# A change to a kernel

A Trainium2 kernel in raw Bass. Each change is traced through the code before it is run; then its result is given, and at the end why.

## The inputs

From the reference program:

~~~python
kernel_name = 'mk_cond_resid_d2_seqx_r8_5a005d'
~~~

The reference program's inputs, by name, type and shape:

~~~text
x: float32 [16, 128, 256]
cond_2048: float32 [16, 256]
L0_cond_W_ih: float32 [256, 768]
L0_cond_W_hh: float32 [256, 768]
L0_cond_b_ih: float32 [768]
L0_cond_b_hh: float32 [768]
L1_cond_ada_w: float32 [256, 1536]
L1_cond_ada_b: float32 [1536]
L1_cond_qkv_w: float32 [256, 6144]
L1_cond_qkv_b: float32 [6144]
L1_cond_out_w: float32 [2048, 256]
L1_cond_out_b: float32 [256]
L1_cond_ffn_w1: float32 [256, 1024]
L1_cond_ffn_b1: float32 [1024]
L1_cond_ffn_w2: float32 [1024, 256]
L1_cond_ffn_b2: float32 [256]
~~~

## The kernel

This version passes the check below. Parts that the changes do not touch are left out, as marked.

~~~python
import concourse.bass as bass
from concourse import mybir
from contextlib import ExitStack
import math
P = 128
B, T, D = 16, 128, 256
KD = D // P
GATES = 3 * D
GM = GATES // P
H, DH = 16, 128
INNER = H * DH
MLP = 4 * D
FM = MLP // P
ADA = 6 * D // P
QUAD = 4
NG = B // QUAD
N = QUAD * T
BS = 8
NBL = T // BS
GB = KD * B
assert BS * B == P
EPS = 1e-6
SCALE = DH ** -0.5
WCOLS = (3 * INNER * KD + H * D + KD * MLP + FM * D)
PB = 4
# ... lines 26 to 34 stand in the diff
B1 = BO + KD
B2 = B1 + FM
NB = B2 + KD
SH1, SC1, G1, SH2, SC2, G2 = (i * KD for i in range(6))
def build(nc, x, cols_in, gate_rows, W_ih, W_hh, ada_a, ada_r, ada_b, weights, out):
    f32, f16 = mybir.dt.float32, mybir.dt.float16
    ALU, ACT, AX = mybir.AluOpType, mybir.ActivationFunctionType, mybir.AxisListType
    ctx = ExitStack()
    with ctx:
        def sb(name, shape, dt=f32, scope=ctx):
            return scope.enter_context(nc.sbuf_tensor(name, shape, dt))
        def sem(name):
            return ctx.enter_context(nc.semaphore(name))
        ident = sb("ident", [P, P])
# ... lines 49 to 51 left out
        ada = sb("ada", [P, ADA, B])
        gbo = sb("gbo", [P, KD, B])
# ... lines 54 to 56 left out
        y_hi = sb("y_hi", [P, KD, B, T], f16)
        y_lo = sb("y_lo", [P, KD, B, T], f16)
# ... lines 59 to 96 left out
        xr2 = sb("xr2", [P, KD, B, T])
# ... lines 98 to 105 left out
        nat0 = sb("nat0", [P, QUAD, D])
        xn = sb("xn", [P, QUAD, D])
        yf = sb("yf", [P, QUAD, KD, T])
        qT_hi = sb("qT_hi", [P, N], f16)
        qT_lo = sb("qT_lo", [P, N], f16)
        kT_hi = sb("kT_hi", [P, N], f16)
        kT_lo = sb("kT_lo", [P, N], f16)
        v_hi = sb("v_hi", [P, 2, N], f16)
# ... lines 114 to 121 stand in the diff
        nmx = sb("nmx", [P, QUAD])
        den = sb("den", [P, QUAD])
        rden = sb("rden", [P, QUAD])
        gated = sb("gated", [P, KD, QUAD, T])
        hf = sb("hf", [P, 2, N])
        hid_hi = sb("hid_hi", [P, 2, N], f16)
        hid_lo = sb("hid_lo", [P, 2, N], f16)
        yT = sb("yT", [P, NG, QUAD, KD, T])
        bank = [ctx.enter_context(nc.psum_tensor(f"bank{i}", [P, 512], f32)) for i in range(8)]
        bT = small[:, 0:NB]
# ... lines 132 to 134 left out
        AT_O = KD * 3 * INNER
        AT_1 = AT_O + H * D
        AT_2 = AT_1 + KD * MLP
        wq_hi, wq_lo = (w[:, 0:AT_O].rearrange("p (k c) -> p k c", k=KD) for w in (w_hi, w_lo))
        wo_hi, wo_lo = (w[:, AT_O:AT_1] for w in (w_hi, w_lo))
        w1_hi, w1_lo = (w[:, AT_1:AT_2].rearrange("p (k c) -> p k c", k=KD) for w in (w_hi, w_lo))
        w2_hi, w2_lo = (w[:, AT_2:WCOLS].rearrange("p (m c) -> p m c", m=FM) for w in (w_hi, w_lo))
# ... lines 142 to 158 left out
        (ln_in, ln_ag, ln_p, ln_nat, ln_T, ln_st, ln_ve, ln_rstd, ln_xn, ln_B, ln_y, ln_hi, ln_lo) = sems(
            "ln_in ln_ag ln_p ln_nat ln_T ln_st ln_ve ln_rstd ln_xn ln_B ln_y ln_hi ln_lo")
# ... lines 161 to 164 left out
        (f_up, f_gelu, f_hi, f_lo, f_down, rest_a, rest_ok, f_out) = sems(
            "f_up f_gelu f_hi f_lo f_down rest_a rest_ok f_out")
        y_out = sem("y_out")
        block = ctx.enter_context(nc.Block())
        halves = (slice(0, GATES // 2), slice(GATES // 2, GATES))
        r_bank, z_bank, n_bank = (bank[0], bank[3]), (bank[1], bank[6]), (bank[2], bank[7])
        r_cols, z_cols = ([ps[:, 0:BS * GB].rearrange("p (t j) -> p t j", t=BS) for ps in pair]
                          for pair in (r_bank, z_bank))
        n_cols = [ps[:, :].rearrange("p (t j s) -> p t j s", t=BS, s=2) for ps in n_bank]
        row_ps, back_ps = bank[5][:, 0:D], bank[5][:, D:2 * D].rearrange("p (k c) -> p k c", k=KD)
# ... lines 175 to 182 stand in the diff
                sp.dma_start(x32[:, n % 4, :, :], x[n, :, :, :]).then_inc(x_in[n % 4], 16)
            def load_pieces(r):
                sp.dma_start(stage[:, r % 2, :], weights[:, r * PB * PC:(r + 1) * PB * PC]).then_inc(stage_in[r % 2], 16)
            sp.dma_start(grow[:, :], gate_rows).then_inc(grow_in, 16)
            sp.dma_start(small[:, :], cols_in).then_inc(small_in, 16)
# ... lines 188 to 190 left out
            sp.dma_start(adaw[:, :, :], ada_a).then_inc(adaw_in, 16)
            sp.dma_start(adab[:, :], ada_b[0:2 * D].unsqueeze(0).broadcast_to([P, 2 * D])).then_inc(adaw_in, 16)
            for r in range(NBL - 1):
                if r > 0:
                    sp.wait_ge(piece_lo, r * PB)
                load_pieces(r + 1)
                if r + 3 < NBL:
                    if r > 0:
                        sp.wait_ge(xr_ok, 2 * r)
# ... lines 200 to 208 stand in the diff
            sp.wait_ge(y_out, 16 * (NG - 1 + QUAD))
        @block.gpsimd
        def _(pool):
            nc.gpsimd.memset(ident[:, :], 0.0).then_inc(ident0, 1)
            pool.wait_ge(ident0, 1)
            nc.gpsimd.affine_select(out=ident[:, :], in_=ident[:, :], compare_op=ALU.not_equal, fill=1.0, base=0,
                                    pattern=[[-1, P]], channel_multiplier=1).then_inc(ident_ok, 1)
            pool.wait_ge(ident_ok, 1)
            nc.gpsimd.tensor_copy(ident16[:, :], ident[:, :]).then_inc(const_ok, 1)
            nc.gpsimd.memset(nhalf[:, :], -0.5).then_inc(const_ok, 1)
            add, sub, gtt = ALU.add, ALU.subtract, nc.gpsimd.tensor_tensor
# ... lines 220 to 249 left out
            rows_rstd(NBL - 1)
            pool.wait_ge(lb_lo, NBL)
            for j in (NBL * PB - 2, NBL * PB - 1):
# ... lines 253 to 272 stand in the diff
                        by_block(gb2[:, k, quad].unsqueeze(2).broadcast_to([P, QUAD, T])), add).then_inc(rest_a, 1)
                pool.wait_ge(rest_a, g * KD + KD)
# ... lines 275 to 287 stand in the diff
        @block.tensor
        def _(pe):
            def product(ps, w, a, start, stop):
                mm = nc.tensor.matmul
                mm(ps, w[0], a[0], start=start, stop=False, skip_group_check=True)
                mm(ps, w[1], a[0], start=False, stop=False, skip_group_check=True)
                return mm(ps, w[0], a[1], start=False, stop=stop, skip_group_check=True)
# ... lines 295 to 394 left out
            def first_head(which, t, start):
                w = slice(which * H * DH, which * H * DH + DH)
                ps = bank[which][:, :].rearrange("p (j t) -> p j t", j=QUAD)[:, :, t]
                for k in range(KD):
                    mm = product(ps, (wq_hi[:, k, w], wq_lo[:, k, w]), (y_hi[:, k, 0:QUAD, t], y_lo[:, k, 0:QUAD, t]),
                                 start and k == 0, k == KD - 1)
                return mm
            before, last = slice(0, T - BS), slice(T - BS, T)
# ... lines 403 to 408 left out
            def norm_rows(g):
                pe.wait_ge(ln_in, g + 1)
                pe.wait_ge(ln_y, g)
                for i in range(QUAD * KD):
                    j, k = i // KD, i % KD
                    at = (j % 2 * KD + k) * P
                    mm = nc.tensor.transpose(bank[6 + j // 2][:, at:at + P], tin[:, j, k, :], ident[:, :])
                mm.then_inc(ln_T, 1)
            def norm_back(g):
                pe.wait_ge(ln_xn, g + 1)
                for i in range(QUAD * KD):
                    j, k = i // KD, i % KD
# ... lines 421 to 563 stand in the diff
            for full, w, landed in ((wih32, W_ih, wih_in), (whh32, W_hh, whh_in)):
                for k in range(KD):
                    act.dma_start(full[:, k, :], w[:, k, :]).then_inc(landed[k], 16)
            def x_high(n):
                act.wait_ge(x_in[n % 4], (n // 4 + 1) * 16)
                nc.scalar.activation(xb_hi[:, n % 2, :, :], x32[:, n % 4, :, :], copy).then_inc(xt_hi, 1)
            def y_high(n):
                act.wait_ge(lb_B, n + 1)
                nc.scalar.activation(y_hi[:, :, :, n * BS:(n + 1) * BS],
                                     back_ps.rearrange("p k (b t) -> p k b t", b=B), copy).then_inc(lb_hi, 1)
# ... lines 574 to 590 left out
            for r in range(NBL):
                for s in range(BS):
# ... lines 593 to 603 left out
                        x_high(r + 2)
                    elif s in (2, 4, 6, 7):
                        piece_high(r * PB + (2, 4, 6, 7).index(s))
# ... lines 607 to 702 stand in the diff
            copy = nc.vector.tensor_copy
            nc.vector.memset(zz[:, :, :], 0.0)
            nc.vector.memset(zr[:, :, :], 0.0).then_inc(zero_ok, 1)
            nc.vector.memset(gpair[:, :], 0.0).then_inc(gpair0, 1)
            def spread(src, n):
                return src.unsqueeze(2).broadcast_to([P, n, B])
            dve.wait_ge(grow_in, 16)
            copy(ghi[:, :], grow[:, :]).then_inc(ghi_ok, 1)
# ... lines 711 to 776 left out
            for r in range(NBL):
                for s in range(BS):
# ... lines 779 to 810 left out
                    elif r == NBL - 1 and s == 5:
                        modulation_sums()
                    elif r == NBL - 1 and s == 7:
                        modulation_gates()
# ... lines 815 to 827 stand in the diff
                tt(part[:, 1, :], even_mean, odd_mean, ALU.subtract).then_inc(ln_ag, 1)
                tt(part[:, 2, :], even_m2, odd_m2, ALU.add).then_inc(ln_ag, 1)
                dve.wait_ge(ln_ag, g * 6 + 3)
                ts(mean[:, :], part[:, 0, :], 0.5, None, ALU.mult).then_inc(ln_ag, 1)
                stt(msq[:, :], part[:, 1, :], 0.25, part[:, 1, :], ALU.mult, ALU.mult).then_inc(ln_ag, 1)
                ts(mvar[:, :], part[:, 2, :], 1.0 / D, EPS, ALU.mult, ALU.add).then_inc(ln_ag, 1)
                dve.wait_ge(ln_ag, g * 6 + 6)
                tt(veps[:, :], msq[:, :], mvar[:, :], ALU.add).then_inc(ln_ve, 1)
            def norm_scale(g):
                dve.wait_ge(ln_rstd, g + 1)
                for j in range(QUAD):
# ... lines 839 to 945 stand in the diff
    from concourse.bass_utils import run_bass_kernel_spmd as _run
    a = {name: _np.asarray(v) for name, v in inputs.items()}
# ... lines 948 to 982 left out
~~~

## The check

Each version is built for the chip and then run in the instruction-level simulator with its race detector on. The run must end, and the outputs must be finite and agree with the reference within bounds. A version can fail by a data race, a semaphore race, a deadlock, NaN or inf, wrong values, a read of memory that it has not written, or a refusal by the build. The simulator fills memory that was never written with NaN and refuses most reads of bytes that still belong to an earlier tile.

## Change 1, to the kernel above

~~~diff
--- before.py
+++ after.py
@@ -26,9 +26,13 @@
 PC = WCOLS // (NBL * PB)
 assert PC * PB * NBL == WCOLS
 GK = 32 + 2 * GM
-NORM_END = 12
+HEADS = NG * H
 LAG = 3
-EARLY = 2
+TILES = NG * FM
+HALF = N // 2
+ROWS_AT, BACK_AT = 13, 18
+FORWARD, BACK = {5: 0, 6: 1}, {9: 0, 10: 1}
+HIGH = {13: 0, 14: 1}
 BI, BH, BA, BQ = 0, GM, 2 * GM, 2 * GM + ADA
 BV = BQ + 2 * H
 BO = BQ + 3 * H
@@ -114,8 +118,8 @@
         v_lo = sb("v_lo", [P, 2, N], f16)
         pT_hi = sb("pT_hi", [P, N], f16)
         pT_lo = sb("pT_lo", [P, N], f16)
-        aT_hi = sb("aT_hi", [P, N], f16)
-        aT_lo = sb("aT_lo", [P, N], f16)
+        aT_hi = sb("aT_hi", [P, 2, N], f16)
+        aT_lo = sb("aT_lo", [P, 2, N], f16)
         prob = sb("prob", [P, QUAD, T])
         pn = sb("pn", [P, 2, QUAD, T])
         mx = sb("mx", [P, QUAD])
@@ -175,8 +179,6 @@
         xr_v = xr[:, :, :, :].rearrange("p k n (b t) -> p k b n t", b=B)
         def by_block(ap):
             return ap.rearrange("p j (n t) -> p j n t", t=BS)
-        def cols(at, n):
-            return slice(at, at + n) if isinstance(at, int) else bass.ds(at, n)
         @block.sync
         def _(sp):
             def load_x(n):
@@ -200,9 +202,9 @@
                     load_x(r + 3)
                 if r == 2:
                     sp.dma_start(adar[:, :, :], ada_r).then_inc(rest_in, 16)
-            with sp.Fori(0, NG - 1) as g:
+            for g in range(NG - 1):
                 sp.wait_ge(f_out, g * QUAD + QUAD)
-                sp.dma_start(out[:, cols(g, 1), :, :, :], yT[:, cols(g, 1), :, :, :]).then_inc(y_out, 16)
+                sp.dma_start(out[:, g, :, :, :], yT[:, g, :, :, :]).then_inc(y_out, 16)
             for j in range(QUAD):
                 sp.wait_ge(f_out, (NG - 1) * QUAD + j + 1)
                 sp.dma_start(out[:, NG - 1, j, :, :], yT[:, NG - 1, j, :, :]).then_inc(y_out, 16)
@@ -253,20 +255,20 @@
                 piece_low(j, T)
             def norm_in(g):
                 pool.wait_ge(o_res, g + 1)
-                if not (isinstance(g, int) and g == 0):
+                if g > 0:
                     pool.wait_ge(ln_T, g)
                 nc.gpsimd.tensor_copy(tin[:, :, :, :].rearrange("p j k t -> p k j t"),
-                                      xr2[:, :, cols(g * QUAD, QUAD), :]).then_inc(ln_in, 1)
+                                      xr2[:, :, g * QUAD:(g + 1) * QUAD, :]).then_inc(ln_in, 1)
             def norm_rstd(g):
                 pool.wait_ge(ln_ve, g + 1)
                 gtt(rstd[:, :], veps[:, :], nhalf[:, 0:QUAD], ALU.pow).then_inc(ln_rstd, 1)
             def norm_low(g):
-                pool.wait_ge(ln_hi, g + 1)
-                quad = cols(g * QUAD, QUAD)
+                pool.wait_ge(ln_hi, 2 * g + 2)
+                quad = slice(g * QUAD, (g + 1) * QUAD)
                 gtt(y_lo[:, :, quad, :].rearrange("p k j t -> p j k t"), yf[:, :, :, :],
                     y_hi[:, :, quad, :].rearrange("p k j t -> p j k t"), sub).then_inc(ln_lo, 1)
             def sum_rest(g):
-                quad = cols(g * QUAD, QUAD)
+                quad = slice(g * QUAD, (g + 1) * QUAD)
                 pool.wait_ge(o_res, g + 1)
                 for k in range(KD):
                     gtt(xr_v[:, k, quad, :, :], xr_v[:, k, quad, :, :],
@@ -275,13 +277,12 @@
                 for k in range(KD):
                     op = gtt(xr_v[:, k, quad, :, :], xr_v[:, k, quad, :, :], by_block(xr2[:, k, quad, :]), add)
                 op.then_inc(rest_ok, 1)
-            norm_in(0)
-            with pool.Fori(0, NG - 1) as g:
+            for g in range(NG - 1):
+                norm_in(g)
                 sum_rest(g)
-            with pool.Fori(0, NG - 1) as g:
                 norm_rstd(g)
-                norm_in(g + 1)
                 norm_low(g)
+            norm_in(NG - 1)
             norm_rstd(NG - 1)
             norm_low(NG - 1)
             sum_rest(NG - 1)
@@ -421,143 +422,157 @@
                     at = (j % 2 * KD + k) * P
                     mm = nc.tensor.transpose(bank[6 + j // 2][:, at:at + P], xn[:, j, k * P:(k + 1) * P], ident[:, :])
                 mm.then_inc(ln_B, 1)
-            def norm_pair(back, pair):
+            def norm_pair(g, back, pair):
                 if back:
-                    pe.wait_ge(ln_xn, 1)
+                    pe.wait_ge(ln_xn, g + 1)
                 else:
-                    pe.wait_ge(ln_in, 1)
+                    pe.wait_ge(ln_in, g + 1)
                 for i in range(2 * KD):
                     j, k = 2 * pair + i // KD, i % KD
                     src = xn[:, j, k * P:(k + 1) * P] if back else tin[:, j, k, :]
                     mm = nc.tensor.transpose(bank[4][:, i * P:(i + 1) * P], src, ident[:, :])
                 mm.then_inc(ln_B if back and pair else ln_T if pair else ln_p, 1)
-            def project_out(g, head, first, last):
-                pe.wait_ge(a_l, g * H + (head + 1))
+            def project_out(d):
+                g, head = d // H, d % H
+                pe.wait_ge(a_l, d + 1)
+                if g > 0 and head == 0:
+                    pe.wait_ge(o_gated, g)
                 for k in range(KD):
-                    w = cols(head * D + k * P, P)
-                    mm = product(bank[6 + k][:, :], (wo_hi[:, w], wo_lo[:, w]), (aT_hi[:, :], aT_lo[:, :]),
-                                 first, last)
-                if last:
+                    w = slice(head * D + k * P, head * D + (k + 1) * P)
+                    mm = product(bank[6 + k][:, :], (wo_hi[:, w], wo_lo[:, w]), (aT_hi[:, d % 2, :], aT_lo[:, d % 2, :]),
+                                 head == 0, head == H - 1)
+                if head == H - 1:
                     mm.then_inc(o_mm, 1)
-            def up(g, m):
-                first = isinstance(g, int) and g == 0
-                quad = cols(g * QUAD, QUAD)
+            def turn(d):
+                pe.wait_ge(s_pn, d + 1)
+                for j in range(QUAD):
+                    mm = nc.tensor.transpose(bank[4][:, j * T:(j + 1) * T], pn[:, d % 2, j, :], ident[:, :])
+                mm.then_inc(p_T, 1)
+            def tall(d, which, free, ready):
+                g, head = d // H, d % H
+                if d == 0:
+                    mm = first_head(which, last, False)
+                else:
+                    pe.wait_ge(free, d)
+                    w = slice((which * H + head) * DH, (which * H + head + 1) * DH)
+                    for k in range(KD):
+                        mm = product(bank[which][:, :], (wq_hi[:, k, w], wq_lo[:, k, w]),
+                                     (y_hi[:, k, g * QUAD:(g + 1) * QUAD, :], y_lo[:, k, g * QUAD:(g + 1) * QUAD, :]),
+                                     k == 0, k == KD - 1)
+                mm.then_inc(ready, 1)
+            def queries(d):
+                tall(d, 0, q_l, q_mm)
+            def keys(d):
+                tall(d, 1, k_l, k_mm)
+            def values(d):
+                g, head = d // H, d % H
+                if d > 0:
+                    pe.wait_ge(v_l, d)
+                w = slice((2 * H + head) * DH, (2 * H + head + 1) * DH)
+                for j in range(QUAD):
+                    for k in range(KD):
+                        mm = product(bank[2][:, j * DH:(j + 1) * DH],
+                                     (y_hi[:, k, g * QUAD + j, :], y_lo[:, k, g * QUAD + j, :]),
+                                     (wq_hi[:, k, w], wq_lo[:, k, w]), j == 0 and k == 0, k == KD - 1)
+                mm.then_inc(v_mm, 1)
+            def scores(d):
+                pe.wait_ge(q_l, d + 1)
+                pe.wait_ge(k_l, d + 1)
+                if d > 0:
+                    pe.wait_ge(s_exp, d)
+                for j in range(QUAD):
+                    c = slice(j * T, (j + 1) * T)
+                    mm = product(bank[3][:, c], (qT_hi[:, c], qT_lo[:, c]), (kT_hi[:, c], kT_lo[:, c]),
+                                 j == 0, True)
+                mm.then_inc(s_mm, 1)
+            def attend(d):
+                pe.wait_ge(p_l, d + 1)
+                for j in range(QUAD):
+                    c = slice(j * T, (j + 1) * T)
+                    mm = product(bank[5][:, c], (v_hi[:, d % 2, c], v_lo[:, d % 2, c]), (pT_hi[:, c], pT_lo[:, c]),
+                                 j == 0, True)
+                mm.then_inc(a_mm, 1)
+            def up(t):
+                g, m = t // FM, t % FM
+                quad = slice(g * QUAD, (g + 1) * QUAD)
                 if m == 0:
                     pe.wait_ge(ln_lo, g + 1)
-                if not (first and m < 2):
-                    pe.wait_ge(f_gelu, g * FM + (m - 1))
+                if t > 1:
+                    pe.wait_ge(f_gelu, t - 1)
                 w = slice(m * P, (m + 1) * P)
                 for k in range(KD):
                     mm = product(bank[m % 2][:, :], (w1_hi[:, k, w], w1_lo[:, k, w]),
                                  (y_hi[:, k, quad, :], y_lo[:, k, quad, :]), k == 0, k == KD - 1)
                 mm.then_inc(f_up, 1)
-            def down(g, m):
-                pe.wait_ge(f_lo, g * FM + (m + 1))
-                if m == 0 and not (isinstance(g, int) and g == 0):
-                    pe.wait_ge(f_out, g * QUAD)
+            def down(t):
+                g, m = t // FM, t % FM
+                pe.wait_ge(f_lo, t + 1)
+                if m == 0 and g > 1:
+                    pe.wait_ge(f_out, (g - 1) * QUAD)
                 for k in range(KD):
-                    w, a = slice(k * P, (k + 1) * P), m % 2
-                    mm = product(bank[2 + k][:, :], (w2_hi[:, m, w], w2_lo[:, m, w]),
-                                 (hid_hi[:, a, :], hid_lo[:, a, :]), m == 0, m == FM - 1)
+                    w = slice(k * P, (k + 1) * P)
+                    mm = product(bank[2 + g % 2 * 2 + k][:, :], (w2_hi[:, m, w], w2_lo[:, m, w]),
+                                 (hid_hi[:, m % 2, :], hid_lo[:, m % 2, :]), m == 0, m == FM - 1)
                 mm.then_inc(f_down, 1)
-            def step(g, i, u, new=True, old=True, add=None, between=None, after=None):
-                done = g * H + i
-                some = not (isinstance(done, int) and done == 0)
-                quad = cols(g * QUAD, QUAD)
-                y = [(y_hi[:, k, quad, :], y_lo[:, k, quad, :]) for k in range(KD)]
-                if old:
-                    pe.wait_ge(s_pn, done - 1)
-                    for j in range(QUAD):
-                        mm = nc.tensor.transpose(bank[4][:, j * T:(j + 1) * T], pn[:, u, j, :], ident[:, :])
-                    mm.then_inc(p_T, 1)
-                if new:
-                    if some:
-                        pe.wait_ge(q_l, done)
-                    for k in range(KD if some else 0):
-                        w = cols(i * DH, DH)
-                        mm = product(bank[0][:, :], (wq_hi[:, k, w], wq_lo[:, k, w]), y[k], k == 0, k == KD - 1)
-                    (mm if some else first_head(0, last, False)).then_inc(q_mm, 1)
-                if add:
-                    project_out(*add)
-                if between:
-                    between[0](*between[1:])
-                if new:
-                    if some:
-                        pe.wait_ge(k_l, done)
-                    for k in range(KD if some else 0):
-                        w = cols((i + H) * DH, DH)
-                        mm = product(bank[1][:, :], (wq_hi[:, k, w], wq_lo[:, k, w]), y[k], k == 0, k == KD - 1)
-                    (mm if some else first_head(1, last, False)).then_inc(k_mm, 1)
-                if old:
-                    pe.wait_ge(p_l, done - 1)
-                    for j in range(QUAD):
-                        c = slice(j * T, (j + 1) * T)
-                        mm = product(bank[5][:, c], (v_hi[:, u, c], v_lo[:, u, c]), (pT_hi[:, c], pT_lo[:, c]),
-                                     j == 0, True)
-                    mm.then_inc(a_mm, 1)
-                if after:
-                    after[0](*after[1:])
-                if new:
-                    if some:
-                        pe.wait_ge(v_l, done)
-                    w = cols((i + 2 * H) * DH, DH)
-                    for j in range(QUAD):
-                        for k in range(KD):
-                            mm = product(bank[2][:, j * DH:(j + 1) * DH],
-                                         (y_hi[:, k, g * QUAD + j, :], y_lo[:, k, g * QUAD + j, :]),
-                                         (wq_hi[:, k, w], wq_lo[:, k, w]), j == 0 and k == 0, k == KD - 1)
-                    mm.then_inc(v_mm, 1)
-                    pe.wait_ge(q_l, done + 1)
-                    pe.wait_ge(k_l, done + 1)
-                    if some:
-                        pe.wait_ge(s_exp, done)
-                    for j in range(QUAD):
-                        c = slice(j * T, (j + 1) * T)
-                        mm = product(bank[3][:, c], (qT_hi[:, c], qT_lo[:, c]), (kT_hi[:, c], kT_lo[:, c]),
-                                     j == 0, True)
-                    mm.then_inc(s_mm, 1)
-            def middle(g):
-                last = isinstance(g, int)
-                for i in range(LAG, NORM_END if last else LAG + 1):
-                    if last and i > LAG:
-                        pe.wait_ge(ln_nat, sum(LAG + n < i for n in pair_steps))
-                    step(g, i, i % 2, add=(g, i - LAG, i == LAG, False),
-                         after=(norm_pair,) + pair_steps[i - LAG] if last and i - LAG in pair_steps else None)
-                with pe.Fori(NORM_END if last else LAG + 1, H - 1, 2) as i:
-                    for u in (0, 1):
-                        step(g, i + u, u, add=(g, i + (u - LAG), False, False))
-            pair_steps = {0: (False, 0), 1: (False, 1), 4: (True, 0), 5: (True, 1)}
-            for i in range(LAG):
-                if i == 1:
+            def last_down():
+                g, m = NG - 1, FM - 1
+                for j in range(QUAD):
+                    if j % 2 == 0:
+                        pe.wait_ge(f_lo, TILES + j // 2)
+                    c = slice(j * T, (j + 1) * T)
+                    for k in range(KD):
+                        w = slice(k * P, (k + 1) * P)
+                        mm = product(bank[2 + g % 2 * 2 + k][:, c], (w2_hi[:, m, w], w2_lo[:, m, w]),
+                                     (hid_hi[:, m % 2, c], hid_lo[:, m % 2, c]), False, True)
+                    mm.then_inc(f_down, 1)
+            for d in range(HEADS):
+                g, i = d // H, d % H
+                if d == 1:
                     pe.wait_ge(piece_lo, NBL * PB)
-                step(0, i, i % 2, old=i >= 2)
-            with pe.Fori(0, NG - 1) as g:
-                middle(g)
-                for i in range(LAG):
-                    step(g + 1, i, i % 2, add=(g, H - LAG + i, False, i == LAG - 1))
-                pe.wait_ge(o_gated, g + 1)
-            middle(NG - 1)
-            add = [(NG - 1, H - LAG + i, False, i == LAG - 1) for i in range(LAG)]
-            step(NG - 1, H, 0, new=False, add=add[0], between=(up, 0, 0))
-            step(NG - 1, H + 1, 1, new=False, add=add[1], between=(up, 0, 1), after=(down, 0, 0))
-            step(NG - 1, H + 2, 0, new=False, old=False, add=add[2])
-            def tiles_to_end(g, normalise):
-                for m in range(EARLY, FM):
-                    up(g, m)
-                    down(g, m - 1)
-                    if normalise and m == EARLY:
-                        pe.wait_ge(o_gated, NG)
-                        norm_rows(g + 1)
-                    if normalise and m == EARLY + 2:
-                        norm_back(g + 1)
-            with pe.Fori(0, NG - 1) as g:
-                tiles_to_end(g, True)
-                up(g + 1, 0)
-                down(g, FM - 1)
-                up(g + 1, 1)
-                down(g + 1, 0)
-            tiles_to_end(NG - 1, False)
-            down(NG - 1, FM - 1)
+                if g > 0 and i - 1 in FORWARD:
+                    pe.wait_ge(ln_nat, 4 * (g - 1) + FORWARD[i - 1] + 1)
+                if g > 0 and i - 1 in BACK:
+                    pe.wait_ge(ln_nat, 4 * (g - 1) + BACK[i - 1] + 3)
+                if d > 1:
+                    turn(d - 2)
+                if d == 0 or d > 2:
+                    queries(d)
+                if d >= LAG and not (g > 0 and i == LAG):
+                    project_out(d - LAG)
+                keys(d)
+                if d > 1:
+                    attend(d - 2)
+                if g > 0 and i in FORWARD:
+                    norm_pair(g - 1, False, FORWARD[i])
+                if g > 0 and i in BACK:
+                    norm_pair(g - 1, True, BACK[i])
+                values(d)
+                if d < 2:
+                    queries(d + 1)
+                scores(d)
+                if g > 0 and i == LAG:
+                    project_out(d - LAG)
+            turn(HEADS - 2)
+            up(0)
+            project_out(HEADS - 3)
+            attend(HEADS - 2)
+            turn(HEADS - 1)
+            up(1)
+            project_out(HEADS - 2)
+            attend(HEADS - 1)
+            down(0)
+            up(2)
+            project_out(HEADS - 1)
+            down(1)
+            for t in range(3, TILES):
+                up(t)
+                down(t - 1)
+                if t == ROWS_AT:
+                    pe.wait_ge(o_gated, NG)
+                    norm_rows(NG - 1)
+                elif t == BACK_AT:
+                    norm_back(NG - 1)
+            last_down()
         @block.scalar
         def _(act):
             copy, ident_f = ACT.Copy, ACT.Identity
@@ -607,96 +622,103 @@
                     elif s == 5 and r > 0:
                         y_high(r - 1)
             y_high(NBL - 1)
-            def norm_high(g):
+            def norm_high(g, half):
                 act.wait_ge(ln_y, g + 1)
-                nc.scalar.activation(y_hi[:, :, cols(g * QUAD, QUAD), :].rearrange("p k j t -> p j k t"),
-                                     yf[:, :, :, :], copy).then_inc(ln_hi, 1)
-            def gate_out(g):
+                two = slice(2 * half, 2 * half + 2)
+                b = slice(g * QUAD + 2 * half, g * QUAD + 2 * half + 2)
+                nc.scalar.activation(y_hi[:, :, b, :].rearrange("p k j t -> p j k t"), yf[:, two, :, :], copy
+                                     ).then_inc(ln_hi, 1)
+            def gate_out(g, k, seqs=range(QUAD)):
                 act.wait_ge(o_mm, g + 1)
-                for k in range(KD):
-                    for j in range(QUAD):
-                        b = g * QUAD + j
-                        op = nc.scalar.activation(gated[:, k, j, :], bank[6 + k][:, j * T:(j + 1) * T], ident_f,
-                                                  bias=gbo[:, k, cols(b, 1)], scale=ada[:, G1 + k, cols(b, 1)])
-                op.then_inc(o_gated, 1)
-            def norm_copy(pair):
-                act.wait_ge(*pair_ready[pair])
-                nc.scalar.activation(nat0[:, 2 * (pair % 2):2 * (pair % 2) + 2, :],
-                                     bank[4][:, :].rearrange("p (j d) -> p j d", j=2), copy).then_inc(ln_nat, 1)
-            pair_ready = [(ln_p, 1), (ln_T, 1), (ln_p, 2), (ln_B, 1)]
-            def feed_forward(g, m):
-                first = isinstance(g, int) and g == 0
-                act.wait_ge(f_up, g * FM + (m + 1))
-                if not (first and m < 2):
-                    act.wait_ge(f_lo, g * FM + (m - 1))
-                nc.scalar.activation(hf[:, m % 2, :], bank[m % 2][:, :], ACT.Gelu,
-                                     bias=bT[:, B1 + m:B1 + m + 1]).then_inc(f_gelu, 1)
-                act.wait_ge(f_gelu, g * FM + (m + 1))
-                if not (first and m < 2):
-                    act.wait_ge(f_down, g * FM + (m - 1))
-                nc.scalar.activation(hid_hi[:, m % 2, :], hf[:, m % 2, :], copy).then_inc(f_hi, 1)
-            def step(g, i, u, new=True, soft=True, old=None, gated_group=None, between=None, after=None):
-                done = g * H + i
-                if old is not None:
-                    act.wait_ge(p_T, done - 1)
-                    nc.scalar.activation(pT_hi[:, :], bank[4][:, :], copy).then_inc(p_h, 1)
-                if soft:
-                    act.wait_ge(s_nm, done)
-                    if not (isinstance(done, int) and done == 1):
-                        act.wait_ge(s_pn, done - 1)
-                    for j in range(QUAD):
-                        op = nc.scalar.activation(prob[:, j, :], bank[3][:, j * T:(j + 1) * T], ACT.Exp,
-                                                  bias=nmx[:, j:j + 1], scale=SCALE, accum_out=den[:, j:j + 1])
-                    op.then_inc(s_exp, 1)
-                if new:
-                    act.wait_ge(q_mm, done + 1)
-                    if soft:
-                        act.wait_ge(s_mm, done)
-                    nc.scalar.activation(qT_hi[:, :], bank[0][:, :], ident_f,
-                                         bias=bT[:, cols(i + BQ, 1)]).then_inc(q_h, 1)
-                    act.wait_ge(k_mm, done + 1)
-                    nc.scalar.activation(kT_hi[:, :], bank[1][:, :], ident_f,
-                                         bias=bT[:, cols(i + BQ + H, 1)]).then_inc(k_h, 1)
-                if gated_group is not None:
-                    gate_out(gated_group)
-                if between:
-                    between[0](*between[1:])
-                if old is not None:
-                    act.wait_ge(a_mm, done - 1)
-                    nc.scalar.activation(aT_hi[:, :], bank[5][:, :], ident_f,
-                                         bias=bT[:, cols(old, 1)]).then_inc(a_h, 1)
-                if after:
-                    after[0](*after[1:])
-                if new:
-                    act.wait_ge(v_mm, done + 1)
-                    nc.scalar.activation(v_hi[:, u, :], bank[2][:, :], copy).then_inc(v_h, 1)
-            def middle(g):
-                last = isinstance(g, int)
-                for i in range(LAG, NORM_END if last else LAG + 1):
-                    step(g, i, i % 2, old=BV + i - 2, after=other[i - LAG] if last and i - LAG in other else None)
-                with act.Fori(NORM_END if last else LAG + 1, H - 1, 2) as i:
-                    for u in (0, 1):
-                        step(g, i + u, u, old=i + (BV + u - 2))
-            other = {0: (norm_copy, 0), 1: (norm_copy, 1), 4: (norm_copy, 2), 5: (norm_copy, 3), 8: (norm_high, 0)}
-            for i in range(LAG):
-                step(0, i, i % 2, soft=i >= 1, old=BV + i - 2 if i >= 2 else None)
-            with act.Fori(0, NG - 1) as g:
-                middle(g)
-                for i in range(LAG):
-                    step(g + 1, i, i % 2, old=BV + (i - 2) % H, gated_group=g if i == LAG - 1 else None)
-            middle(NG - 1)
-            step(NG - 1, H, 0, new=False, old=BV + H - 2, between=(feed_forward, 0, 0))
-            step(NG - 1, H + 1, 1, new=False, soft=False, old=BV + H - 1, between=(feed_forward, 0, 1))
-            gate_out(NG - 1)
-            with act.Fori(0, NG - 1) as g:
-                for m in range(EARLY, FM):
-                    feed_forward(g, m)
-                    if m == EARLY + 3:
-                        norm_high(g + 1)
-                for m in range(EARLY):
-                    feed_forward(g + 1, m)
-            for m in range(EARLY, FM):
-                feed_forward(NG - 1, m)
+                for j in seqs:
+                    b = g * QUAD + j
+                    op = nc.scalar.activation(gated[:, k, j, :], bank[6 + k][:, j * T:(j + 1) * T], ident_f,
+                                              bias=gbo[:, k, b:b + 1], scale=ada[:, G1 + k, b:b + 1])
+                if k == KD - 1 and seqs[-1] == QUAD - 1:
+                    op.then_inc(o_gated, 1)
+            def norm_copy(g, back, pair):
+                if pair == 0:
+                    act.wait_ge(ln_p, 2 * g + back + 1)
+                elif back:
+                    act.wait_ge(ln_B, g + 1)
+                else:
+                    act.wait_ge(ln_T, g + 1)
+                nc.scalar.activation(nat0[:, 2 * pair:2 * pair + 2, :], bank[4][:, :].rearrange("p (j d) -> p j d", j=2),
+                                     copy).then_inc(ln_nat, 1)
+            def prob_high(d):
+                act.wait_ge(p_T, d + 1)
+                nc.scalar.activation(pT_hi[:, :], bank[4][:, :], copy).then_inc(p_h, 1)
+            def softmax(d):
+                act.wait_ge(s_nm, d + 1)
+                if d > 0:
+                    act.wait_ge(s_pn, d)
+                for j in range(QUAD):
+                    op = nc.scalar.activation(prob[:, j, :], bank[3][:, j * T:(j + 1) * T], ACT.Exp,
+                                              bias=nmx[:, j:j + 1], scale=SCALE, accum_out=den[:, j:j + 1])
+                op.then_inc(s_exp, 1)
+            def query_high(d):
+                act.wait_ge(q_mm, d + 1)
+                if d > 0:
+                    act.wait_ge(s_mm, d)
+                nc.scalar.activation(qT_hi[:, :], bank[0][:, :], ident_f,
+                                     bias=bT[:, BQ + d % H:BQ + d % H + 1]).then_inc(q_h, 1)
+            def key_high(d):
+                act.wait_ge(k_mm, d + 1)
+                nc.scalar.activation(kT_hi[:, :], bank[1][:, :], ident_f,
+                                     bias=bT[:, BQ + H + d % H:BQ + H + d % H + 1]).then_inc(k_h, 1)
+            def value_high(d):
+                act.wait_ge(v_mm, d + 1)
+                nc.scalar.activation(v_hi[:, d % 2, :], bank[2][:, :], copy).then_inc(v_h, 1)
+            def attend_high(d):
+                act.wait_ge(a_mm, d + 1)
+                nc.scalar.activation(aT_hi[:, d % 2, :], bank[5][:, :], ident_f,
+                                     bias=bT[:, BV + d % H:BV + d % H + 1]).then_inc(a_h, 1)
+            def feed_forward(t, parts=(slice(0, N),)):
+                a = t % 2
+                act.wait_ge(f_up, t + 1)
+                if t > 1:
+                    act.wait_ge(f_lo, t - 1)
+                    act.wait_ge(f_down, t - 1)
+                for i, c in enumerate(parts):
+                    nc.scalar.activation(hf[:, a, c], bank[a][:, c], ACT.Gelu,
+                                         bias=bT[:, B1 + t % FM:B1 + t % FM + 1]).then_inc(f_gelu, 1)
+                    act.wait_ge(f_gelu, t + i + 1)
+                    nc.scalar.activation(hid_hi[:, a, c], hf[:, a, c], copy).then_inc(f_hi, 1)
+            for d in range(HEADS):
+                g, i = d // H, d % H
+                if d > 1:
+                    prob_high(d - 2)
+                if d > 0:
+                    softmax(d - 1)
+                query_high(d)
+                key_high(d)
+                if g > 0 and i == LAG - 1:
+                    gate_out(g - 1, 0)
+                if d > 1:
+                    attend_high(d - 2)
+                if g > 0 and i in FORWARD:
+                    norm_copy(g - 1, False, FORWARD[i])
+                if g > 0 and i in BACK:
+                    norm_copy(g - 1, True, BACK[i])
+                if g > 0 and i in HIGH:
+                    norm_high(g - 1, HIGH[i])
+                value_high(d)
+                if g > 0 and i == LAG - 1:
+                    gate_out(g - 1, 1)
+            prob_high(HEADS - 2)
+            softmax(HEADS - 1)
+            feed_forward(0)
+            attend_high(HEADS - 2)
+            prob_high(HEADS - 1)
+            feed_forward(1)
+            attend_high(HEADS - 1)
+            for t in range(2, TILES - 1):
+                feed_forward(t)
+                if 4 <= t < 8:
+                    gate_out(NG - 1, (t - 4) // 2, range(2 * (t % 2), 2 * (t % 2) + 2))
+                elif t in (BACK_AT + 3, BACK_AT + 4):
+                    norm_high(NG - 1, t - BACK_AT - 3)
+            feed_forward(TILES - 1, (slice(0, HALF), slice(HALF, N)))
         @block.vector
         def _(dve):
             tt, ts, stt = nc.vector.tensor_tensor, nc.vector.tensor_scalar, nc.vector.scalar_tensor_tensor
@@ -815,13 +837,15 @@
             for work in row_work.values():
                 work(NBL - 1)
             def rows(g, j):
-                return nat0[:, j, :] if isinstance(g, int) else bank[6 + j // 2][:, j % 2 * D:(j % 2 + 1) * D]
+                return nat0[:, j, :] if g < NG - 1 else bank[6 + j // 2][:, j % 2 * D:(j % 2 + 1) * D]
             def norm_stats(g):
-                if isinstance(g, int):
-                    dve.wait_ge(ln_nat, 2)
-                dve.wait_ge(ln_T, g + 1)
+                if g < NG - 1:
+                    dve.wait_ge(ln_nat, 4 * g + 2)
+                else:
+                    dve.wait_ge(ln_T, g + 1)
                 for j in range(QUAD):
                     nc.vector.bn_stats(st6[:, j, :], rows(g, j)).then_inc(ln_st, 1)
+            def norm_var(g):
                 dve.wait_ge(ln_st, g * QUAD + QUAD)
                 even_mean, even_m2, odd_mean, odd_m2 = (st6[:, :, i] for i in (1, 2, 4, 5))
                 tt(part[:, 0, :], even_mean, odd_mean, ALU.add).then_inc(ln_ag, 1)
@@ -839,107 +863,119 @@
                     op = ts(xn[:, j, :], rows(g, j), mean[:, j:j + 1], rstd[:, j:j + 1],
                             ALU.subtract, ALU.mult)
                 op.then_inc(ln_xn, 1)
-            def norm_modulate(g, seqs=range(QUAD)):
-                if isinstance(g, int):
-                    dve.wait_ge(ln_nat, 4)
+            def norm_modulate(g, seqs):
+                if g < NG - 1:
+                    dve.wait_ge(ln_nat, 4 * g + 4)
                 else:
+                    dve.wait_ge(ln_B, g + 1)
+                if g > 0:
                     dve.wait_ge(ln_lo, g)
-                dve.wait_ge(ln_B, g + 1)
                 for j in seqs:
                     for k in range(KD):
-                        b = cols(g * QUAD + j, 1)
-                        op = ts(yf[:, j, k, :], rows(g, j)[:, k * P:(k + 1) * P], ada[:, SC2 + k, b],
-                                ada[:, SH2 + k, b], ALU.mult, ALU.add)
+                        b = g * QUAD + j
+                        op = ts(yf[:, j, k, :], rows(g, j)[:, k * P:(k + 1) * P], ada[:, SC2 + k, b:b + 1],
+                                ada[:, SH2 + k, b:b + 1], ALU.mult, ALU.add)
                 if seqs[-1] == QUAD - 1:
                     op.then_inc(ln_y, 1)
-            def feed_forward(g, m):
-                dve.wait_ge(f_hi, g * FM + (m + 1))
-                tt(hid_lo[:, m % 2, :], hf[:, m % 2, :], hid_hi[:, m % 2, :], ALU.subtract).then_inc(f_lo, 1)
-            def step(g, i, u, new=True, soft=True, old=None, between=None, after=None):
-                done = g * H + i
-                if soft:
-                    dve.wait_ge(s_mm, done)
-                    nc.vector.reduce_max(mx[:, :], bank[3][:, :].rearrange("p (j s) -> p j s", j=QUAD),
-                                         AX.X).then_inc(s_mx, 1)
-                    dve.wait_ge(s_mx, done)
-                    nc.vector.tensor_scalar_mul(nmx[:, :], mx[:, :], -SCALE).then_inc(s_nm, 1)
-                    dve.wait_ge(v_h, done)
-                    tt(v_lo[:, 1 - u, :], bank[2][:, :], v_hi[:, 1 - u, :], ALU.subtract).then_inc(v_l, 1)
-                if old is not None:
-                    dve.wait_ge(p_h, done - 1)
-                    tt(pT_lo[:, :], bank[4][:, :], pT_hi[:, :], ALU.subtract).then_inc(p_l, 1)
-                if soft:
-                    dve.wait_ge(s_exp, done)
-                    nc.vector.reciprocal(rden[:, :], den[:, :]).then_inc(s_rd, 1)
-                    dve.wait_ge(s_rd, done)
-                    tt(pn[:, 1 - u, :, :], prob[:, :, :], rden[:, :].unsqueeze(2).broadcast_to([P, QUAD, T]),
-                       ALU.mult).then_inc(s_pn, 1)
-                if new:
-                    dve.wait_ge(q_h, done + 1)
-                    stt(qT_lo[:, :], bank[0][:, :], bT[:, cols(i + BQ, 1)], qT_hi[:, :], ALU.add,
-                        ALU.subtract).then_inc(q_l, 1)
-                    dve.wait_ge(k_h, done + 1)
-                    stt(kT_lo[:, :], bank[1][:, :], bT[:, cols(i + BQ + H, 1)], kT_hi[:, :], ALU.add,
-                        ALU.subtract).then_inc(k_l, 1)
-                if between:
-                    between[0](*between[1:])
-                if old is not None:
-                    dve.wait_ge(a_h, done - 1)
-                    stt(aT_lo[:, :], bank[5][:, :], bT[:, cols(old, 1)], aT_hi[:, :], ALU.add,
-                        ALU.subtract).then_inc(a_l, 1)
-                if after:
-                    after[0](*after[1:])
-            def middle(g):
-                last = isinstance(g, int)
-                for i in range(LAG, NORM_END if last else LAG + 1):
-                    step(g, i, i % 2, old=BV + i - 2, after=other[i - LAG] if last and i - LAG in other else None)
-                with dve.Fori(NORM_END if last else LAG + 1, H - 1, 2) as i:
-                    for u in (0, 1):
-                        step(g, i + u, u, old=i + (BV + u - 2))
+            def score_max(d):
+                dve.wait_ge(s_mm, d + 1)
+                nc.vector.reduce_max(mx[:, :], bank[3][:, :].rearrange("p (j s) -> p j s", j=QUAD),
+                                     AX.X).then_inc(s_mx, 1)
+                dve.wait_ge(s_mx, d + 1)
+                nc.vector.tensor_scalar_mul(nmx[:, :], mx[:, :], -SCALE).then_inc(s_nm, 1)
+            def value_low(d):
+                dve.wait_ge(v_h, d + 1)
+                tt(v_lo[:, d % 2, :], bank[2][:, :], v_hi[:, d % 2, :], ALU.subtract).then_inc(v_l, 1)
+            def prob_low(d):
+                dve.wait_ge(p_h, d + 1)
+                tt(pT_lo[:, :], bank[4][:, :], pT_hi[:, :], ALU.subtract).then_inc(p_l, 1)
+            def softmax(d):
+                dve.wait_ge(s_exp, d + 1)
+                nc.vector.reciprocal(rden[:, :], den[:, :]).then_inc(s_rd, 1)
+                dve.wait_ge(s_rd, d + 1)
+                tt(pn[:, d % 2, :, :], prob[:, :, :], rden[:, :].unsqueeze(2).broadcast_to([P, QUAD, T]),
+                   ALU.mult).then_inc(s_pn, 1)
+            def query_low(d):
+                dve.wait_ge(q_h, d + 1)
+                stt(qT_lo[:, :], bank[0][:, :], bT[:, BQ + d % H:BQ + d % H + 1], qT_hi[:, :], ALU.add,
+                    ALU.subtract).then_inc(q_l, 1)
+            def key_low(d):
+                dve.wait_ge(k_h, d + 1)
+                stt(kT_lo[:, :], bank[1][:, :], bT[:, BQ + H + d % H:BQ + H + d % H + 1], kT_hi[:, :], ALU.add,
+                    ALU.subtract).then_inc(k_l, 1)
+            def attend_low(d):
+                dve.wait_ge(a_h, d + 1)
+                stt(aT_lo[:, d % 2, :], bank[5][:, :], bT[:, BV + d % H:BV + d % H + 1], aT_hi[:, d % 2, :], ALU.add,
+                    ALU.subtract).then_inc(a_l, 1)
             def residual(g):
-                quad = cols(g * QUAD, QUAD)
+                quad = slice(g * QUAD, (g + 1) * QUAD)
                 dve.wait_ge(o_gated, g + 1)
                 for k in range(KD):
                     op = tt(by_block(xr2[:, k, quad, :]), by_block(gated[:, k, :, :]), xr_v[:, k, quad, :, :], ALU.add)
                 op.then_inc(o_res, 1)
-            other = {2: (norm_stats, 0), 3: (norm_scale, 0), 6: (norm_modulate, 0, (0, 1)),
-                     7: (norm_modulate, 0, (2, 3))}
-            for i in range(LAG):
-                step(0, i, i % 2, soft=i >= 1, old=BV + i - 2 if i >= 2 else None)
-            with dve.Fori(0, NG - 1) as g:
-                middle(g)
-                for i in range(LAG):
-                    step(g + 1, i, i % 2, old=BV + (i - 2) % H)
-                residual(g)
-            middle(NG - 1)
-            step(NG - 1, H, 0, new=False, old=BV + H - 2, between=(feed_forward, 0, 0))
-            step(NG - 1, H + 1, 1, new=False, soft=False, old=BV + H - 1, between=(feed_forward, 0, 1))
-            residual(NG - 1)
-            def sum_group(g):
-                dve.wait_ge(f_down, g * FM + FM)
+            def feed_forward(t, parts=(slice(0, N),)):
+                for i, c in enumerate(parts):
+                    dve.wait_ge(f_hi, t + i + 1)
+                    tt(hid_lo[:, t % 2, c], hf[:, t % 2, c], hid_hi[:, t % 2, c], ALU.subtract).then_inc(f_lo, 1)
+            def sum_group(g, seqs):
+                dve.wait_ge(f_down, (g + 1) * FM)
                 dve.wait_ge(rest_ok, g + 1)
-                for j in range(QUAD):
-                    b = cols(g * QUAD + j, 1)
+                for j in seqs:
+                    if g == NG - 1:
+                        dve.wait_ge(f_down, (g + 1) * FM + j)
+                    b = g * QUAD + j
                     for k in range(KD):
-                        op = stt(yT[:, cols(g, 1), j, k, :].rearrange("p g (n t) -> p g n t", t=BS),
-                                 by_block(bank[2 + k][:, j * T:(j + 1) * T].unsqueeze(1)), ada[:, G2 + k, b],
-                                 xr_v[:, k, b, :, :], ALU.mult, ALU.add)
+                        op = stt(yT[:, g, j, k, :].rearrange("p (n t) -> p n t", t=BS),
+                                 bank[2 + g % 2 * 2 + k][:, j * T:(j + 1) * T].rearrange("p (n t) -> p n t", t=BS),
+                                 ada[:, G2 + k, b:b + 1], xr_v[:, k, b, :, :], ALU.mult, ALU.add)
                     op.then_inc(f_out, 1)
-            with dve.Fori(0, NG - 1) as g:
-                for m in range(EARLY, FM):
-                    feed_forward(g, m)
-                    if m == EARLY:
-                        norm_stats(g + 1)
-                    elif m == EARLY + 1:
-                        norm_scale(g + 1)
-                    elif m == EARLY + 2:
-                        norm_modulate(g + 1)
-                sum_group(g)
-                for m in range(EARLY):
-                    feed_forward(g + 1, m)
-            for m in range(EARLY, FM):
-                feed_forward(NG - 1, m)
-            sum_group(NG - 1)
+            for d in range(HEADS):
+                g, i = d // H, d % H
+                if d > 0:
+                    score_max(d - 1)
+                    value_low(d - 1)
+                if d > 1:
+                    prob_low(d - 2)
+                if d > 0:
+                    softmax(d - 1)
+                query_low(d)
+                key_low(d)
+                if d > 1:
+                    attend_low(d - 2)
+                if g > 0 and i == LAG:
+                    residual(g - 1)
+                elif g > 0 and i == 7:
+                    norm_stats(g - 1)
+                    norm_var(g - 1)
+                elif g > 0 and i == 8:
+                    norm_scale(g - 1)
+                elif g > 0 and i in (11, 12):
+                    norm_modulate(g - 1, range(2 * (i - 11), 2 * (i - 11) + 2))
+            score_max(HEADS - 1)
+            value_low(HEADS - 1)
+            prob_low(HEADS - 2)
+            softmax(HEADS - 1)
+            feed_forward(0)
+            attend_low(HEADS - 2)
+            prob_low(HEADS - 1)
+            feed_forward(1)
+            attend_low(HEADS - 1)
+            for t in range(2, TILES - 1):
+                feed_forward(t)
+                if t >= FM and t % FM < 2:
+                    sum_group(t // FM - 1, range(2 * (t % FM), 2 * (t % FM) + 2))
+                elif t == FM + 2:
+                    residual(NG - 1)
+                elif t == ROWS_AT:
+                    norm_stats(NG - 1)
+                elif t == ROWS_AT + 1:
+                    norm_var(NG - 1)
+                elif t == ROWS_AT + 3:
+                    norm_scale(NG - 1)
+                if t in (BACK_AT + 1, BACK_AT + 2):
+                    norm_modulate(NG - 1, range(2 * (t - BACK_AT - 1), 2 * (t - BACK_AT - 1) + 2))
+            feed_forward(TILES - 1, (slice(0, HALF), slice(HALF, N)))
+            sum_group(NG - 1, range(QUAD))
 def kernel(**inputs):
     import numpy as _np
     import concourse.bacc as _bacc
~~~

### Trace

1. Inventory, in diff order.
- Constants: HEADS=64, TILES=32, HALF=256, ROWS_AT=13, BACK_AT=18, and the FORWARD/BACK/HIGH maps.
- `aT_hi/lo` gain a second slot.
- sync: the `Fori` over `out` is unrolled (`f_out`, `y_out`).
- Pool: the order for groups 0 to 2 becomes norm_in, sum_rest, norm_rstd, norm_low; `ln_hi` counts two per group.
- PE: heads are unrolled. Groups 0 to 2 are normalised through bank 4 during attention, `down` alternates banks 2,3 and 4,5, and `last_down` is split per sequence.
- ACT: the same unrolling, with split `gate_out`, `norm_high` and last `feed_forward`.
- DVE: the same, with `norm_var` separate and `sum_group` split and waiting per sequence at the end.

2. The `aT` slots. `attend_high(d)` writes slot d%2 after `act.wait_ge(a_mm, d + 1)`. The slot's earlier reader, `project_out(d-2)`, is issued on PE in step d+1, or after `scores` when that step has i==3 and g>0. `attend(d)` is issued in step d+2. The Trainium skill's tensor page says MATMULs start and complete in program order, so `a_mm` covers that reader.

3. Bank 5 at i==3, g>0 (d=19). Here `project_out(16)` moves behind `scores`, so its `a_l` wait no longer precedes `attend(17)`. Is bank 5 still being read for head 16? `attend(17)` waits `p_l` 18. `prob_low(17)` follows `attend_low(16)` on the VectorE strict FIFO, and `attend_low(16)` waited `a_h` 17. The moved block's cover is replaced by `p_l`.

4. Bank 4 as a normalisation buffer. At d=21, `norm_pair(0, False, 0)` follows `attend(19)`, which waited `p_l` 20, so `prob_low(19)` has left bank 4. `turn(20)` at d=22 waits `ln_nat` 4·0+0+1=1. Steps 23, 26 and 27 wait 2, 3 and 4. Group 1's values are 5 to 8. `ln_p` gets two increments per group: the copies wait 2g+1 and 2g+2. These all match.

5. `nat0` and `yf`. The back copies follow `ln_xn`, PE and `ln_p`/`ln_B`, so `norm_scale` has read `nat0`. `norm_modulate` reads at i=11,12 after `ln_nat` 4g+4. Its `yf` writes wait `ln_lo` g, and `norm_low` waited both halves by `pool.wait_ge(ln_hi, 2 * g + 2)`. ACT runs `norm_high` at i=13,14, after `ln_y`.

6. First heads. At d=0, PE does queries(0), keys(0), values(0), queries(1), scores(0). queries(1) reads weight columns up to 6144+256=6400, piece 19 or 20 of 320 columns. It runs before the `piece_lo` 64 wait. values(0) already read up to 10240+128, piece 32, in the earlier version at the same place; the guarding wait is among left-out lines. The new access lies in earlier pieces, so it adds no later requirement. Bank 0 reuse waits `q_l` 1, and query_high(1) waits `s_mm` 1. queries(2) waits `q_l` 2, which needs scores(0) and softmax(0). No cycle appears.

7. Output projection across groups. At d=18, project_out(15) raises `o_mm` to 1. ACT gates k=0 and then k=1, and `o_gated` becomes 1. PE waits for it in project_out(16) at d=19, after scores. ACT value_high(18) needs only values(18), already issued. residual(0) on DVE at i=3 follows. No cycle here.

8. Attention tail. up(0) and up(1) overwrite banks 0 and 1; scores(63) waited `q_l` and `k_l` 64. attend(62) waits `p_l` 63, turn(63) follows it, and project_out(62) waits `a_l` 63 before attend(63). down(0) into banks 2,3 waits `f_lo` 1, which comes after value_low(63) and softmax(63). project_out(63) waits `a_l` 64 before anything writes bank 5 again.

9. Feed-forward middle. down(8) is group 1 in banks 4,5, free since `a_l` 64. down(16) waits `f_out` 4 and down(24) waits `f_out` 8. The DVE sums are at t=8,9, t=16,17 and t=24,25. gate_out for group 3 runs at t=4..7, o_gated=4 at t=7, residual at t=10, norm_in(3), norm_rows at t=13, stats 13, var 14, scale 16, norm_back 18, modulate 19,20, high 21,22, and up(24) waits `ln_lo` 4. Each producer precedes its consumer without a circle.

10. Counts at the last tile, t=31. ACT raises `f_gelu` and `f_hi` to 32 and 33, and DVE raises `f_lo` to 32 and 33. `last_down` waits 32 at j=0 and 33 at j=2. Thirty-one earlier `down` calls plus four give `f_down` 32,33,34,35, matching `dve.wait_ge(f_down, (g + 1) * FM + j)`. The values are sound, with start=False on columns already opened by m=0.

11. Which banks do these overlap in? For g=3, PE writes `bank[2 + g % 2 * 2 + k][:, c]`: banks 4 and 5, for every j. DVE reads `bank[2 + g % 2 * 2 + k][:, j * T:(j + 1) * T]`: the same banks. DVE's sequence 0 starts once `f_down` is 32. PE's sequence 1 needs nothing more. Sequences 2 and 3 need only `f_lo` 33, raised by the DVE instruction directly before `sum_group(NG - 1, ...)`.

12. Does a line hold PE back until DVE has left the bank? Between j=0 and j=3 PE waits only on `f_lo`. It never waits on `f_out`. On the DVE side, `f_down` 32 promises only that columns 0:128 are final. After `f_lo` 33, PE begins j=2 on bank 4 columns 256:384 while DVE begins j=0 on bank 4 columns 0:128. All 128 partitions, hence all quadrants, are involved. `rest_ok` could delay DVE, but PE does not wait on it and it gives no ordering with the PE writes.

13. Are disjoint columns enough? The Trainium skill's PSUM page says no: a TensorE write and a VectorE read in one bank and quadrant raise `PSUM_COLLISION` even with disjoint columns, and the guard must be by bank. The replaced `sum_group` waited `f_down` g·8+8, when all writes to both banks were complete. The split removes exactly that cover.

14. Other split reads. The two halves of ACT's last Gelu read bank 1, which PE no longer writes. Split gate_out reads banks 6,7 after the full `o_mm`. Neither repeats the pattern.

15. Weighing. Semaphore values, slots and cross-group reuse close. One fault stands: banks 4 and 5 are read by DVE for the early sequences while PE still accumulates the later ones, with nothing ordering them. The forecast is a PSUM bank conflict at the tail. The remaining doubt is whether the detector judges by bank or by byte.

Verdict before the run: it fails with a data race (chance of passing: 27 in 100).

### Result

The version deadlocked.

~~~text
DeadlockException: Deadlock detected!
simulate(): machine quiescent with 46 timeline(s) still parked — deadlock:
  core 0 I-11487: parked on SemWait { wait: SyncWait { sync_type: semaphore, id: 169, ant_name: Some("ln_xn"), wait_mode: sem_ge_imm, wait_value: Some(4), wait_reg: None }, receive_overhead_ns: 29 }
  core 0 I-11506: p
~~~

## Trying a fix

The cut message shows 46 parked timelines; its readable one waits for `ln_xn` at 4. That is `norm_back(NG - 1)` on PE, called at t=18. Only `norm_scale` raises `ln_xn`, once per group, so groups 0 to 2 give 3. The fourth belongs to DVE's `elif t == ROWS_AT + 3`, t=16. But 16 >= FM and 16 % 8 is 0, so the new `sum_group` branch takes that step and `norm_scale(NG - 1)` is never issued. The repair must issue it on DVE by t=18, before `feed_forward(19)`; an `if` of its own keeps the intended step. The other printed chains on a loop index have disjoint cases. Running to the end also exposes the bank fault of steps 11 to 13, so `sum_group` must wait for all four `last_down` increments.

~~~diff
--- before.py
+++ after.py
@@ -923,5 +923,5 @@
                 for j in seqs:
                     if g == NG - 1:
-                        dve.wait_ge(f_down, (g + 1) * FM + j)
+                        dve.wait_ge(f_down, (g + 1) * FM + QUAD - 1)
                     b = g * QUAD + j
                     for k in range(KD):
@@ -971,5 +971,5 @@
                 elif t == ROWS_AT + 1:
                     norm_var(NG - 1)
-                elif t == ROWS_AT + 3:
+                if t == ROWS_AT + 3:
                     norm_scale(NG - 1)
                 if t in (BACK_AT + 1, BACK_AT + 2):
~~~

At t=16 DVE now sums half of group 1 and then scales group 3, bringing `ln_xn` to 4 before PE needs it at t=18. The sum needs `f_down` 16, which `down(15)` gives without `norm_back`, so no cycle forms. The last sum waits for 35, which is 31 plus 4, and PE never waits on that sum, so banks 4 and 5 are quiet when read. The remaining risk is a fault in the tail that the deadlock hid. Chance of passing: 84 in 100.

The patched version passed the check.

The run confirms that emitting `norm_scale(NG - 1)` at t=16 ends the deadlock, and that this patch cures it; the patched version was not run on a chip. No run tested the wait for 35 alone, so "also exposes the bank fault" is unproven as a statement about the check. By the printed code that wait orders the bank accesses. It gives up summing early sequences while `last_down` still writes later ones.

## Why change 1 failed

The deciding rule is in the code: an `elif` is skipped once an earlier branch of its chain holds. Before the change, `sum_group(g)` stood after the loop over `m`, and the chain held only the three normalisation calls, so no sum could displace one. A chip would hang too, since no instruction in the program supplies the missing increment.

The trace in hindsight. Step 9 went wrong. It listed the sums at "t=16,17" and, in the next sentence, "scale 16", then concluded "Each producer precedes its consumer without a circle." It assumed that both calls at t=16 were emitted. Counting the emitted `norm_scale` calls gives three, against PE's wait for 4.

Steps 11 to 13 describe a real second hazard under the Trainium skill's bank and quadrant rule, but it lies in `last_down` and the final `sum_group`, which the failing run never reached. The patched version orders these accesses, so its pass does not show whether the detector would report them. Step 15 ranked this late hazard first because the certain earlier hang had been missed. Its sentence "Semaphore values, slots and cross-group reuse close" does not hold for `ln_xn`. The other counts, in steps 4, 6 and 10, hold on recount.

To carry over. When unrolled work is scheduled by an `if`/`elif` chain on the loop index, evaluate the whole chain at every special index and count the calls actually emitted against the largest wait on their semaphore.
